# A change to a kernel

A Trainium2 kernel in Tile. Each change is traced through the code before it is run; then its result is given, and at the end why.

## The inputs

From the reference program:

~~~python
kernel_name = 'mk_adj_preln_d2_adj_512_a450c2'
def setup_inputs(seed: int = 0):
    np.random.seed(seed)
    _w = jnp.asarray
    def _rec_inputs():
        import jax
        import jax.numpy as jnp
        _gk = jax.random.key(seed)
        x = -0.0002928 + 1 * jax.random.normal(jax.random.fold_in(_gk, 1), (128, 128, 512), jnp.float32)
        _a = jax.random.bernoulli(jax.random.fold_in(_gk, 2), 0.03125, (128, 128, 128))
        _a = jnp.logical_or(_a, jnp.swapaxes(_a, -1, -2))
        _a = jnp.logical_or(_a, jnp.eye(128, dtype=bool))
        _af = _a.astype(jnp.float32)
        _af = _af * jax.random.uniform(jax.random.fold_in(_gk, 3), (128, 128, 128), jnp.float32, 0.05, 1)
        adj = _af
        _nm = jnp.ones((128, 128), dtype=bool)
        nodemask = jnp.where(_nm, 1.0, 0.0).astype(jnp.float32)
        return x, adj, nodemask
    x, adj, nodemask = _rec_inputs()
    def _L0_gnn_setup():
        import jax, jax.numpy as jnp
        import numpy as np
        B, N, DIN, DOUT, K = (4, 2048, 512, 512, 3)
        key = jax.random.key(seed)
        ks = jax.random.split(key, 8)
        X = jax.random.normal(ks[0], (B, N, DIN), dtype=jnp.float32)
        A = jax.random.uniform(ks[1], (B, N, N), dtype=jnp.float32)
        Wv = jax.random.normal(ks[2], (DIN, DOUT), dtype=jnp.float32) * 0.02
        bv = jax.random.normal(ks[3], (DOUT,), dtype=jnp.float32) * 0.02
        aw = jax.random.normal(ks[4], (2 * DOUT, 1), dtype=jnp.float32) * 0.05
        ab = jax.random.normal(ks[5], (1,), dtype=jnp.float32) * 0.05
        Wk = jax.random.normal(ks[6], (K, DIN, DOUT), dtype=jnp.float32) * 0.02
        bk = jax.random.normal(ks[7], (K, DOUT), dtype=jnp.float32) * 0.02
        return {'X': X, 'A': A, 'Wv': Wv, 'bv': bv, 'aw': aw, 'ab': ab, 'Wk': Wk, 'bk': bk}
    _L0_gnn_all = _L0_gnn_setup()
    _L0_gnn_in = {k: v for k, v in _L0_gnn_all.items() if k in ('Wv', 'bv', 'aw', 'ab', 'Wk', 'bk', )}
    del _L0_gnn_all
    def _L1_gnn_setup():
        import jax, jax.numpy as jnp
        import numpy as np
        B, N, IN_DIM, ATT_DIM = (2, 8192, 512, 512)
        key = jax.random.key(seed)
        k1, k2, k3, k4 = jax.random.split(key, 4)
        X = jax.random.normal(k1, (B, N, IN_DIM), dtype=jnp.float32)
        adj = jax.random.uniform(k2, (B, N, N), dtype=jnp.float32)
        mask = jnp.ones((B, N), dtype=jnp.float32)
        Wqk = jax.random.normal(k3, (IN_DIM, 2 * ATT_DIM), dtype=jnp.float32) / np.sqrt(IN_DIM)
        Wv = jax.random.normal(k4, (IN_DIM, IN_DIM), dtype=jnp.float32) / np.sqrt(IN_DIM)
        return {'X': X, 'adj': adj, 'mask': mask, 'Wqk': Wqk, 'Wv': Wv}
    _L1_gnn_all = _L1_gnn_setup()
    _L1_gnn_in = {k: v for k, v in _L1_gnn_all.items() if k in ('Wqk', 'Wv', )}
    del _L1_gnn_all
    return {
        "x": x,
        "adj": adj,
        "nodemask": nodemask,
        "L0_gnn_Wv": _L0_gnn_in["Wv"],
        "L0_gnn_bv": _L0_gnn_in["bv"],
        "L0_gnn_aw": _L0_gnn_in["aw"],
        "L0_gnn_ab": _L0_gnn_in["ab"],
        "L0_gnn_Wk": _L0_gnn_in["Wk"],
        "L0_gnn_bk": _L0_gnn_in["bk"],
        "L1_gnn_Wqk": _L1_gnn_in["Wqk"],
        "L1_gnn_Wv": _L1_gnn_in["Wv"],
    }
~~~

## The kernel

This version passes the check below.

~~~python
from contextlib import ExitStack
import concourse.bass as bass
import concourse.tile as tile
from concourse import mybir
from concourse.masks import make_identity
from concourse._compat import with_exitstack
FP = mybir.dt.float32
AF = mybir.ActivationFunctionType
OP = mybir.AluOpType
AX = mybir.AxisListType
@with_exitstack
def kernel_body(
    ctx: ExitStack,
    tc: tile.TileContext,
    x: bass.AP,
    adj: bass.AP,
    nodemask: bass.AP,
    wv0: bass.AP,
    bv0: bass.AP,
    aw: bass.AP,
    ab: bass.AP,
    wk: bass.AP,
    bk: bass.AP,
    wqk: bass.AP,
    wv1: bass.AP,
    out: bass.AP,
):
    nc = tc.nc
    B, N, D = x.shape
    K = wk.shape[0]
    P = 128
    DC = D // P
    HC = DC // 2
    HD = D // 2
    G = 2
    S32 = 32
    Q = P // S32
    NP = B // G
    EPS = 1e-5
    assert N == P and B <= P and B % G == 0 and D == 4 * P and K == 3
    const = ctx.enter_context(tc.tile_pool(name="const", bufs=1))
    loads = ctx.enter_context(tc.tile_pool(name="loads", bufs=3))
    front = ctx.enter_context(tc.tile_pool(name="front", bufs=2))
    small = ctx.enter_context(tc.tile_pool(name="small", bufs=3))
    ps_m = ctx.enter_context(tc.tile_pool(name="ps_m", bufs=4, space=bass.MemoryType.PSUM))
    ps_t = ctx.enter_context(tc.tile_pool(name="ps_t", bufs=4, space=bass.MemoryType.PSUM))
    dram = ctx.enter_context(tc.tile_pool(name="dram", bufs=3, space=bass.MemoryType.DRAM))
    setup_ctx = ExitStack()
    setup = setup_ctx.enter_context(tc.tile_pool(name="setup", bufs=1))
    late = {}
    def bcast(ap, offset, n):
        return bass.AP(tensor=ap.tensor, offset=ap.offset + offset, ap=[[0, P], [1, n]])
    xg, ag, agb = {}, {}, {}
    def load(p):
        s = slice(p * G, (p + 1) * G)
        xg[p] = loads.tile([P, G, D], FP, name="xg")
        nc.sync.dma_start(xg[p], x[s].rearrange("b n d -> n b d"))
        ag[p] = loads.tile([P, G, N], FP, name="ag")
        nc.sync.dma_start(ag[p], adj[s].rearrange("b n m -> n b m"))
        agb[p] = loads.tile([P, G, Q, S32], FP, name="agb", bufs=2)
        v = adj[s].rearrange("g (q b) (c i) -> c b (g q) i", b=S32, i=S32)
        for c in range(Q):
            nc.gpsimd.dma_start(agb[p][c * S32:(c + 1) * S32].rearrange("p g q i -> p (g q) i"), v[c])
    nc.scalar.preload_act_table_set("natural_log_exp_and_others")
    load(0)
    e01 = setup.tile([P, HC, 2, HD], FP, name="e01")
    nm = setup.tile([B, N], FP, name="nm")
    ab_bc = setup.tile([P, 1], FP, name="ab_bc")
    wpool = setup_ctx.enter_context(tc.tile_pool(name="wpool", bufs=2))
    uctx = ExitStack()
    upool = uctx.enter_context(tc.tile_pool(name="upool", bufs=2))
    aw_bc = upool.tile([P, 2, D], FP, name="aw_bc", bufs=1)
    nc.sync.dma_start(aw_bc.rearrange("p a d -> p (a d)"), bcast(aw, 0, 2 * D))
    bv_bc = upool.tile([P, D], FP, name="bv_bc", bufs=1)
    ident = const.tile([P, P], FP, name="ident")
    make_identity(nc, ident)
    eps = const.tile([P, 1], FP, name="eps")
    nc.vector.memset(eps, EPS)
    def spread(dst, col):
        nc.tensor.transpose(dst, col.to_broadcast([P, P]), ident)
    def wqk_chunk(a, o):
        w = wpool.tile([P, DC, P], FP, name=f"w{a}")
        at = a * D + o * P
        nc.scalar.dma_start(w, wqk[:, at:at + P].rearrange("(c p) o -> p c o", p=P))
        return w
    wchunks = {o: [wqk_chunk(a, o) for a in range(2)] for o in range(2)}
    u_bc = const.tile([P, 2, D], FP, name="u_bc")
    ucol = small.tile([P, 2, DC], FP, name="ucol", bufs=1)
    ccol = small.tile([P, 2], FP, name="ccol", bufs=1)
    cz = const.tile([P, 1], FP, name="cz")
    maskT = const.tile([P, B], FP, name="maskT")
    wscale = const.tile([P, B], FP, name="wscale")
    def attention_weights():
        for c in range(DC):
            w = upool.tile([P, D], FP, name="wv0_sb")
            nc.sync.dma_start(w, wv0[c * P:(c + 1) * P])
            for a in range(2):
                junk = front.tile([P, D], FP, name="junk", bufs=1)
                nc.vector.scalar_tensor_tensor(junk, w, 1.0, aw_bc[:, a, :], op0=OP.mult,
                                               op1=OP.mult, accum_out=ucol[:, a, c:c + 1])
        nc.sync.dma_start(bv_bc, bcast(bv0, 0, D))
        nc.sync.dma_start(ab_bc, bcast(ab, 0, 1))
        nc.sync.dma_start(nm, nodemask)
        for a in range(2):
            pu = ps_t.tile([P, DC, P], FP, name="pt")
            for c in range(DC):
                spread(pu[:, c, :], ucol[:, a, c:c + 1])
            nc.scalar.copy(u_bc[:, a, :], pu.rearrange("p c i -> p (c i)"))
        for a in range(2):
            junk = front.tile([P, D], FP, name="junk", bufs=1)
            nc.vector.scalar_tensor_tensor(junk, bv_bc, 1.0, aw_bc[:, a, :],
                                           op0=OP.mult, op1=OP.mult, accum_out=ccol[:, a:a + 1])
        nc.vector.tensor_scalar(cz, ccol[:, 0:1], ccol[:, 1:2], ab_bc, op0=OP.add, op1=OP.add)
        pm = ps_t.tile([P, DC, P], FP, name="pt")
        nc.tensor.transpose(pm[:, 0, :B], nm, ident[:B, :B])
        nc.scalar.copy(maskT, pm[:, 0, :B])
        nc.scalar.activation(wscale, maskT, AF.Copy, scale=float(D) ** -0.5)
    def rows(dst, w, kh):
        for c in range(DC):
            at = c * P + kh * HC * S32
            nc.sync.dma_start(dst[c * S32:(c + 1) * S32],
                              w[at:at + HC * S32].rearrange("(f a) o -> a f o", a=S32))
    def block0(pool, name, kh, nh):
        t = pool.tile([P, K, HC, HD], FP, name=name)
        rows(t[:, 0], wk[0, :, nh * HD:(nh + 1) * HD], kh)
        for k in range(1, K):
            src = wk[k, kh * HD:(kh + 1) * HD, nh * HD:(nh + 1) * HD]
            nc.sync.dma_start(t[:, k], src.rearrange("(c p) o -> p c o", p=P))
        return t
    def combine(b11, b12, b21, b22, name, shape):
        t = [const.tile([P] + shape, FP, name=f"{name}{i}") for i in range(1, 5)]
        nc.vector.tensor_sub(t[0], b12, b11)
        nc.vector.tensor_sub(t[1], b22, t[0])
        nc.vector.tensor_sub(t[2], b22, b12)
        nc.vector.tensor_sub(t[3], b21, t[1])
        return dict(zip((5, 6, 7, 4, 1, 2, 3), t + [b11, b21, b22]))
    bsum = const.tile([P, D], FP, name="bsum")
    blocks0, right0 = {}, {}
    def stacked_weights():
        blocks0["b11"] = block0(const, "b11", 0, 0)
        blocks0["b12"] = block0(bpool, "b12", 0, 1)
        blocks0["b22"] = block0(const, "b22", 1, 1)
        blocks0["b21"] = block0(const, "b21", 1, 0)
        nc.sync.dma_start(bsum, bcast(bk, 0, D))
        for k in range(1, K):
            t = bpool.tile([P, D], FP, name="bk_bc")
            nc.sync.dma_start(t, bcast(bk, k * D, D))
            nc.vector.tensor_add(bsum, bsum, t)
    e = {(kh, nh): e01 if (kh, nh) == (0, 1) else
         const.tile([P, HC, 2, HD], FP, name=f"e{kh}{nh}") for kh in range(2) for nh in range(2)}
    right1 = {}
    def score_matrix():
        pm = [ps_m.tile([P, D], FP, name="pm") for _ in range(DC)]
        for o in range(DC):
            ws = wchunks.pop(o)
            wt = []
            for a in range(2):
                p = ps_t.tile([P, DC, P], FP, name="pt")
                for c in range(DC):
                    nc.tensor.transpose(p[:, c, :], ws[a][:, c, :], ident)
                t = wpool.tile([P, D], FP, name=f"wt{a}")
                if a:
                    nc.scalar.copy(t, p.rearrange("p c i -> p (c i)"))
                else:
                    nc.scalar.copy(t.rearrange("p (f c a) -> p f c a", f=Q, c=DC),
                                   p.rearrange("p c (f a) -> p f c a", f=Q))
                wt.append(t)
            if o + 2 < DC:
                wchunks[o + 2] = [wqk_chunk(a, o + 2) for a in range(2)]
            for c in range(DC):
                nc.tensor.matmul(pm[c], wt[0][:, c * P:(c + 1) * P], wt[1],
                                 start=(o == 0), stop=(o == DC - 1))
        for c in range(DC):
            for nh in range(2):
                nc.scalar.copy(e[c // HC, nh][:, c % HC, 0, :], pm[c][:, nh * HD:(nh + 1) * HD])
    def norm_relu(src, name, pool):
        mv = small.tile([P, G, 2], FP, name="mv")
        for j in range(G):
            st = small.tile([P, 6], FP, name="st")
            nc.vector.bn_stats(st, src[:, j, :])
            nc.vector.bn_aggr(mv[:, j, :], st)
        mean, var = mv[:, :, 0], mv[:, :, 1]
        r = small.tile([P, 6, G], FP, name="r")
        nc.scalar.activation(r[:, 0], var, AF.Ln, bias=eps)
        nc.scalar.activation(r[:, 1], r[:, 0], AF.Exp, scale=-0.5)
        nc.vector.tensor_mul(r[:, 2], r[:, 1], r[:, 1])
        nc.vector.scalar_tensor_tensor(r[:, 3], var, EPS, r[:, 2], op0=OP.add, op1=OP.mult)
        nc.vector.tensor_scalar(r[:, 4], r[:, 3], -0.5, 1.5, op0=OP.mult, op1=OP.add)
        rs = small.tile([P, 2, G], FP, name="rs")
        nc.vector.tensor_mul(rs[:, 0], r[:, 1], r[:, 4])
        nc.vector.scalar_tensor_tensor(rs[:, 1], mean, -1.0, rs[:, 0], op0=OP.mult, op1=OP.mult)
        h = pool.tile([P, G, D], FP, name=name)
        for j in range(G):
            nc.scalar.activation(h[:, j, :], src[:, j, :], AF.Relu,
                                 bias=rs[:, 1, j:j + 1], scale=rs[:, 0, j:j + 1])
        return h
    cols = [const.tile([P, S32], FP, name=f"col{i}") for i in range(6)]
    for t in cols:
        nc.gpsimd.memset(t, 0.0)
    H, HV, S, PZ, X, SX, AT, T, TT, X1, H2, X2, SX2 = ({} for _ in range(13))
    def norm0(p):
        if p + 1 < NP and p + 1 not in xg:
            load(p + 1)
        h = H[p] = norm_relu(xg[p], "h", front)
        HV[p] = by_blocks(h)
    def score_sums(p):
        h = H[p]
        s = S[p] = cols[p % 3]
        for j in range(G):
            for a in range(2):
                junk = front.tile([P, D], FP, name="junk", bufs=1)
                nc.vector.scalar_tensor_tensor(junk, h[:, j, :], 1.0, u_bc[:, a, :], op0=OP.mult,
                                               op1=OP.mult, accum_out=s[:, a * G + j:a * G + j + 1])
        PZ[p] = spread_pair(s, "pz", p > 0)
    def by_blocks(h):
        hd = dram.tile([G, P, D], FP, name="hd")
        nc.sync.dma_start(hd.rearrange("g n d -> n g d"), h)
        hv = front.tile([P, G, Q, P], FP, name="hv")
        v = hd.rearrange("g (q b) (c i) -> c b (g q) i", b=S32, i=P)
        for c in range(DC):
            nc.sync.dma_start(hv[c * S32:(c + 1) * S32].rearrange("p g q i -> p (g q) i"), v[c])
        return hv
    def transposed(hv, dst):
        for j in range(G):
            nc.vector.transpose(dst[:, j].rearrange("p f (n b) -> p f n b", n=Q),
                                hv[:, j].rearrange("p n (f a) -> p f n a", f=Q))
    def spread_pair(col, name, by_dma):
        if by_dma:
            t = small.tile([P, S32], FP, name=f"{name}t", bufs=1)
            nc.vector.transpose(t, col)
            d = dram.tile([G, Q, S32], FP, name=f"{name}d")
            for j in range(G):
                nc.gpsimd.dma_start(d[j], t[j::S32])
            dst = front.tile([P, G, N], FP, name=name, bufs=1)
            nc.gpsimd.dma_start(dst.rearrange("p g n -> p (g n)"), bcast(d, 0, G * N))
            return dst
        pz = ps_t.tile([P, DC, P], FP, name="pt")
        for j in range(G):
            spread(pz[:, j, :], col[:, j:j + 1])
        return pz[:, :G]
    def attention(p, room):
        a, s, pz = ag.pop(p), S.pop(p), PZ.pop(p)
        z = room.rearrange("p (g n) -> p g n", g=G)
        for j in range(G):
            nc.vector.tensor_scalar(z[:, j, :], pz[:, j, :], s[:, G + j:G + j + 1], cz, op0=OP.add, op1=OP.add)
        nc.vector.scalar_tensor_tensor(z, z, 0.2, z, op0=OP.mult, op1=OP.max)
        ex = z
        nc.scalar.activation(ex, z, AF.Exp)
        d = small.tile([P, 2, G], FP, name="d")
        for j in range(G):
            nc.vector.scalar_tensor_tensor(ex[:, j, :], ex[:, j, :], 1.0, a[:, j, :], op0=OP.mult,
                                           op1=OP.mult, accum_out=d[:, 0, j:j + 1])
        nc.vector.tensor_scalar(d[:, 0], d[:, 0], 1e-12, None, op0=OP.add)
        nc.vector.reciprocal(d[:, 1], d[:, 0])
        t = T[p] = front.tile([P, G, N], FP, name="t", bufs=1)
        for j in range(G):
            nc.vector.tensor_scalar(t[:, j, :], ex[:, j, :], d[:, 1, j:j + 1], None, op0=OP.mult)
        AT[p] = front.tile([P, G, N], FP, name="aT", bufs=3)
        nc.vector.transpose(AT[p].rearrange("p g n -> p (g n)"),
                            agb.pop(p).rearrange("p g q i -> p (g q i)"))
        for j in range(G):
            b = p * G + j
            nc.scalar.activation(AT[p][:, j, :], AT[p][:, j, :], AF.Copy, scale=maskT[:, b:b + 1])
    def t_transposed(p):
        t, tt = T.pop(p), front.tile([P, G, 2, N], FP, name="tt", bufs=1)
        pt = ps_t.tile([P, DC, P], FP, name="pt")
        for j in range(G):
            nc.tensor.transpose(pt[:, j, :], t[:, j, :], ident)
        nc.scalar.copy(tt[:, :, 0, :], pt[:, :G, :])
        pt = ps_t.tile([P, DC, P], FP, name="pt")
        for j in range(G):
            nc.tensor.matmul(pt[:, j, :], t[:, j, :], tt[:, j, 0, :], start=True, stop=True)
        nc.scalar.copy(tt[:, :, 1, :], pt[:, :G, :])
        TT[p] = tt
    def propagate(p):
        h, tt = H.pop(p), TT.pop(p)
        for j in range(G):
            for kh in range(2):
                pt = ps_t.tile([P, HC, 2, N], FP, name="pt")
                for c in range(HC):
                    at = (kh * HC + c) * P
                    nc.tensor.matmul(pt[:, c].rearrange("p k n -> p (k n)"), h[:, j, at:at + P],
                                     tt[:, j].rearrange("p k n -> p (k n)"), start=True, stop=True)
                nc.scalar.copy(X[p][:, 1:3, j, kh].rearrange("p k c n -> p c k n"), pt)
    def left_sums(a, pool, name, width):
        s = pool.tile([P, 4] + width, FP, name=name, bufs=1)
        nc.vector.tensor_add(s[:, 0], a[1, 0], a[1, 1])
        nc.vector.tensor_sub(s[:, 1], s[:, 0], a[0, 0])
        nc.vector.tensor_sub(s[:, 2], a[0, 0], a[1, 0])
        nc.vector.tensor_sub(s[:, 3], a[0, 1], s[:, 1])
        return dict(zip((5, 6, 7, 3, 1, 2, 4),
                        [s[:, 0], s[:, 1], s[:, 2], s[:, 3], a[0, 0], a[0, 1], a[1, 1]]))
    def products(left, right):
        def product(bank, i, first):
            _, n, m = left[i].shape
            chunks = [(k, c) for k in range(n) for c in range(m // P)]
            for at, (k, c) in enumerate(chunks):
                r = right[i][:, k, c]
                nc.tensor.matmul(bank[:, :r.shape[-1]], left[i][:, k, c * P:(c + 1) * P], r,
                                 start=(first and at == 0), stop=(at == len(chunks) - 1),
                                 skip_group_check=True)
        return product
    def prepare0(p):
        a = {(j, kh): X[p][:, :, j, kh].rearrange("p k c n -> p k (c n)")
             for j in range(G) for kh in range(2)}
        SX[p] = left_sums(a, front, "sx", [K, HD])
    def strassen0(p, steps):
        product = products(SX.pop(p), right0)
        X.pop(p)
        lo, hi = bsum[:, :HD], bsum[:, HD:]
        hb = X1[p] = front.tile([P, G, D], FP, name="x1", bufs=3)
        s = front.tile([P, 4, HD], FP, name="s0", bufs=1)
        ba, bb, bc = (ps_m.tile([P, D], FP, name="pm") for _ in range(3))
        a, b, c = ba[:, :HD], bb[:, :HD], bc[:, :HD]
        product(ba, 1, True)
        nc.vector.tensor_add(s[:, 0], a, hi)
        nc.vector.tensor_add(s[:, 1], a, lo)
        product(bb, 6, True)
        nc.vector.tensor_add(s[:, 2], b, s[:, 1])
        steps[0]()
        product(bc, 7, True)
        steps[1](s[:, 1])
        product(bb, 5, False)
        nc.vector.tensor_add(s[:, 3], b, s[:, 0])
        nc.vector.tensor_add(hb[:, 1, HD:], c, s[:, 3])
        steps[2]()
        end(s[:, 3, :G])
        product(ba, 2, False)
        nc.vector.tensor_add(hb[:, 0, :HD], a, lo)
        product(bb, 3, False)
        nc.vector.tensor_add(hb[:, 0, HD:], b, s[:, 0])
        product(bc, 4, False)
        nc.vector.tensor_add(hb[:, 1, :HD], c, s[:, 2])
        xs = xg.pop(p)
        for j in range(G):
            nc.vector.scalar_tensor_tensor(hb[:, j, :], hb[:, j, :], 0.0, xs[:, j, :],
                                           op0=OP.max, op1=OP.add)
    def strassen1(p, ahead):
        product = products(SX2.pop(p), R1)
        X2.pop(p)
        yv = late["p"].tile([P, G, 2, 2, HD], FP, name="yv")
        o = [[yv[:, j, nh].rearrange("p k d -> p (k d)") for nh in range(2)] for j in range(G)]
        s = late["p"].tile([P, 3, D], FP, name="s1")
        a, b, c = (ps_m.tile([P, D], FP, name="pm") for _ in range(3))
        product(a, 1, True)
        nc.scalar.copy(s[:, 0], a)
        product(b, 6, True)
        nc.vector.tensor_add(s[:, 1], b, s[:, 0])
        product(c, 7, True)
        agg = [aggregate(p, 0)]
        product(b, 5, False)
        nc.vector.tensor_add(s[:, 2], b, s[:, 0])
        nc.vector.tensor_add(o[1][1], c, s[:, 2])
        if ahead < NP:
            score_sums(ahead)
        product(a, 2, False)
        nc.scalar.copy(o[0][0], a)
        agg.append(aggregate(p, 1))
        H2.pop(p), AT.pop(p)
        product(b, 3, False)
        nc.vector.tensor_add(o[0][1], b, s[:, 0])
        product(c, 4, False)
        nc.vector.tensor_add(o[1][0], c, s[:, 1])
        return yv, scores(p, yv, agg)
    def aggregate(p, j):
        pa = ps_t.tile([P, D], FP, name="pt")
        nc.tensor.matmul(pa, AT[p][:, j, :], H2[p][:, j, :], start=True, stop=True)
        return pa
    def scores(p, yv, agg):
        w = cols[3 + p % 3]
        for j in range(G):
            junk = front.tile([P, D], FP, name="junk", bufs=1)
            b = p * G + j
            nc.vector.scalar_tensor_tensor(
                junk.rearrange("p (k d) -> p k d", k=2), agg[j].rearrange("p (k d) -> p k d", k=2),
                wscale[:, b:b + 1], yv[:, j, :, 0, :], op0=OP.mult, op1=OP.mult,
                accum_out=w[:, j:j + 1])
        return w
    def finish(peak, p, yv, ws, pw):
        w = ws[:, :6 * G].rearrange("p (k g) -> p k g", g=G)
        nc.vector.tensor_reduce(peak, pw, AX.X, OP.max, negate=True)
        for j in range(G):
            ej = front.tile([P, N], FP, name="ej")
            nc.scalar.activation(ej, pw[:, j, :], AF.Exp, bias=peak[:, j:j + 1],
                                 accum_out=w[:, 2, j:j + 1])
        nc.vector.tensor_add(w[:, 3], w[:, 0], peak)
        nc.scalar.activation(w[:, 4], w[:, 3], AF.Exp)
        nc.vector.reciprocal(w[:, 5], w[:, 2])
        nc.vector.tensor_mul(w[:, 3], w[:, 4], w[:, 5])
        x1 = X1.pop(p)
        for j in range(G):
            o = x1[:, j, :].rearrange("p (k d) -> p k d", k=2)
            nc.vector.scalar_tensor_tensor(o, yv[:, j, :, 1, :], w[:, 3, j:j + 1], o,
                                           op0=OP.mult, op1=OP.add)
        nc.sync.dma_start(out[p * G:(p + 1) * G].rearrange("b n d -> n b d"), x1)
    def begin(p):
        X[p] = front.tile([P, K, G, 2, HC, N], FP, name="x")
        transposed(HV.pop(p), X[p][:, 0].rearrange("p j h c n -> p j (h c) n"))
    norm0(0)
    attention_weights()
    score_sums(0)
    attention(0, front.tile([P, D], FP, name="junk", bufs=1)[:, :G * N])
    uctx.close()
    bpool = setup_ctx.enter_context(tc.tile_pool(name="bpool", bufs=1))
    score_matrix()
    stacked_weights()
    t_transposed(0)
    begin(0)
    propagate(0)
    prepare0(0)
    right0.update(combine(name="t", shape=[K, HC, HD], **blocks0))
    norm0(1)
    score_sums(1)
    for kh in range(2):
        for nh in range(2):
            rows(e[kh, nh][:, :, 1, :], wv1[:, nh * HD:(nh + 1) * HD], kh)
    R1 = None
    ends = []
    def end(peak=None):
        while ends:
            finish(small.tile([P, G], FP, name="peak") if peak is None else peak, *ends.pop())
    for p in range(NP + 1):
        if p < NP:
            if p + 1 < NP:
                n = p + 1
                steps = (lambda: begin(n), lambda room: attention(n, room), lambda: t_transposed(n))
            else:
                steps = (lambda *_: None,) * 3
            strassen0(p, steps)
            if p + 1 < NP:
                propagate(p + 1)
        else:
            end()
        if p == 0:
            right1.update(combine(e[0, 0], e[0, 1], e[1, 0], e[1, 1], "f", [HC, 2, HD]))
            setup_ctx.close()
            R1 = {i: t.rearrange("p (s c) k o -> p s c (k o)", s=1) for i, t in right1.items()}
            late["p"] = ctx.enter_context(tc.tile_pool(name="late", bufs=1))
        if p < NP:
            H2[p] = norm_relu(X1[p], "h2", late["p"])
            hv2 = by_blocks(H2[p])
        if p + 2 < NP:
            norm0(p + 2)
        if p > 0:
            yv, w = strassen1(p - 1, p + 2)
        elif p + 2 < NP:
            score_sums(p + 2)
        if p + 1 < NP:
            prepare0(p + 1)
        if p > 0:
            ends.append((p - 1, yv, w, spread_pair(w, "pw", p < NP)))
        if p < NP:
            X2[p] = late["p"].tile([P, G, 2, HC, N], FP, name="x2")
            transposed(hv2, X2[p].rearrange("p j h c n -> p j (h c) n"))
            a = {(j, kh): X2[p][:, j, kh:kh + 1].rearrange("p k c n -> p k (c n)")
                 for j in range(G) for kh in range(2)}
            SX2[p] = left_sums(a, late["p"], "sx2", [1, HD])
    end()
_INS = ['x', 'adj', 'nodemask', 'L0_gnn_Wv', 'L0_gnn_bv', 'L0_gnn_aw', 'L0_gnn_ab', 'L0_gnn_Wk',
        'L0_gnn_bk', 'L1_gnn_Wqk', 'L1_gnn_Wv']
def kernel(**inputs):
    import numpy as _np
    import concourse.bacc as _bacc
    import concourse.tile as _tile
    from concourse import mybir as _mybir
    from concourse.bass_utils import run_bass_kernel_spmd as _run
    nc = _bacc.Bacc("TRN2", target_bir_lowering=False, num_devices=1)
    arrays, args = {}, []
    for name in _INS:
        a = _np.ascontiguousarray(inputs[name])
        arrays[f"in_{name}_dram"] = a
        args.append(nc.dram_tensor(f"in_{name}_dram", a.shape, _mybir.dt.from_np(a.dtype), kind="ExternalInput").ap())
    args.append(nc.dram_tensor("out_0_dram", inputs['x'].shape, _mybir.dt.float32, kind="ExternalOutput").ap())
    with _tile.TileContext(nc) as tc:
        kernel_body(tc, *args)
    r = _run(nc, [arrays], core_ids=[0])
    return r.results[0]["out_0_dram"]
~~~

## The check

Each version is built for the chip and then run in the instruction-level simulator with its race detector on. The run must end, and the outputs must be finite and agree with the reference within bounds. A version can fail by a data race, a semaphore race, a deadlock, NaN or inf, wrong values, a read of memory that it has not written, or a refusal by the build. The simulator fills memory that was never written with NaN and refuses most reads of bytes that still belong to an earlier tile. Tile gives a tile its slot at its first write; tiles of one tag take their slots in the order in which the code first writes them, while other ready work may be reordered; a deadlock over slots is found when the kernel is built. The race detector takes semaphore waits and drains, with what follows from them, as order. Queue order serves between TensorE's matmuls and transposes, except in the row-tile case below; on another engine it does not order a compute instruction's write after an earlier compute instruction's read, whatever the distance. It also counts as data races, when nothing orders them, two engines on one PSUM bank and 32-partition quadrant, reads included; two matmuls from different row tiles of one tiling mode into one bank and quadrant; and two Pool instructions in which different Q7 cores both read or both write the same 16 partitions, the cores being counted from each operand's start partition. A wait on an engine's compute instruction covers its earlier compute instructions. Most reads of SBUF or PSUM bytes last written under another tensor's name are refused, padding included.

## Change 1, to the kernel above

~~~diff
--- before.py
+++ after.py
@@ -52,30 +52,42 @@
         return bass.AP(tensor=ap.tensor, offset=ap.offset + offset, ap=[[0, P], [1, n]])
     xg, ag, agb = {}, {}, {}
     def load(p):
+        load_x(p)
+        load_agb(p)
+    def load_x(p):
         s = slice(p * G, (p + 1) * G)
         xg[p] = loads.tile([P, G, D], FP, name="xg")
         nc.sync.dma_start(xg[p], x[s].rearrange("b n d -> n b d"))
         ag[p] = loads.tile([P, G, N], FP, name="ag")
         nc.sync.dma_start(ag[p], adj[s].rearrange("b n m -> n b m"))
+    def load_agb(p, gate=None):
+        s = slice(p * G, (p + 1) * G)
         agb[p] = loads.tile([P, G, Q, S32], FP, name="agb", bufs=2)
+        if gate is not None:
+            nc.gpsimd.tensor_copy(agb[p][:, 0, 0, 0:1], gate)
         v = adj[s].rearrange("g (q b) (c i) -> c b (g q) i", b=S32, i=S32)
         for c in range(Q):
             nc.gpsimd.dma_start(agb[p][c * S32:(c + 1) * S32].rearrange("p g q i -> p (g q) i"), v[c])
     nc.scalar.preload_act_table_set("natural_log_exp_and_others")
-    load(0)
+    load_x(0)
     e01 = setup.tile([P, HC, 2, HD], FP, name="e01")
     nm = setup.tile([B, N], FP, name="nm")
     ab_bc = setup.tile([P, 1], FP, name="ab_bc")
+    awc = setup.tile([P, 2, DC], FP, name="awc")
+    bvc = setup.tile([P, DC], FP, name="bvc")
     wpool = setup_ctx.enter_context(tc.tile_pool(name="wpool", bufs=2))
-    uctx = ExitStack()
-    upool = uctx.enter_context(tc.tile_pool(name="upool", bufs=2))
-    aw_bc = upool.tile([P, 2, D], FP, name="aw_bc", bufs=1)
-    nc.sync.dma_start(aw_bc.rearrange("p a d -> p (a d)"), bcast(aw, 0, 2 * D))
-    bv_bc = upool.tile([P, D], FP, name="bv_bc", bufs=1)
+    b12 = setup.tile([P, K, HC, HD], FP, name="b12")
+    f = [const.tile([P, HC, 2, HD], FP, name=f"f{i}") for i in range(1, 5)]
+    wv0_sb = [f[c // 2].rearrange("p c k o -> p (c k o)")[:, c % 2 * D:(c % 2 + 1) * D]
+              for c in range(DC)]
+    aw_bc = f[2].rearrange("p c k o -> p (c k o)").rearrange("p (a d) -> p a d", a=2)
+    awr = f[3].rearrange("p c k o -> p (c k o)")[0:1]
     ident = const.tile([P, P], FP, name="ident")
     make_identity(nc, ident)
     eps = const.tile([P, 1], FP, name="eps")
     nc.vector.memset(eps, EPS)
+    ones = const.tile([P, P], FP, name="ones")
+    nc.vector.memset(ones, 1.0)
     def spread(dst, col):
         nc.tensor.transpose(dst, col.to_broadcast([P, P]), ident)
     def wqk_chunk(a, o):
@@ -83,34 +95,41 @@
         at = a * D + o * P
         nc.scalar.dma_start(w, wqk[:, at:at + P].rearrange("(c p) o -> p c o", p=P))
         return w
-    wchunks = {o: [wqk_chunk(a, o) for a in range(2)] for o in range(2)}
+    nc.scalar.dma_start(awr, aw.rearrange("n o -> o n"))
+    wchunks = {0: [wqk_chunk(a, 0) for a in range(2)]}
+    for c in range(DC):
+        nc.sync.dma_start(wv0_sb[c], wv0[c * P:(c + 1) * P])
+    wchunks[1] = [wqk_chunk(a, 1) for a in range(2)]
     u_bc = const.tile([P, 2, D], FP, name="u_bc")
     ucol = small.tile([P, 2, DC], FP, name="ucol", bufs=1)
     ccol = small.tile([P, 2], FP, name="ccol", bufs=1)
     cz = const.tile([P, 1], FP, name="cz")
     maskT = const.tile([P, B], FP, name="maskT")
     wscale = const.tile([P, B], FP, name="wscale")
-    def attention_weights():
+    def wv0_sums():
+        for a in range(2):
+            pb = ps_t.tile([P, D], FP, name="pt")
+            nc.tensor.matmul(pb, ones[0:1, :], awr[:, a * D:(a + 1) * D], start=True, stop=True)
+            nc.scalar.copy(aw_bc[:, a, :], pb)
         for c in range(DC):
-            w = upool.tile([P, D], FP, name="wv0_sb")
-            nc.sync.dma_start(w, wv0[c * P:(c + 1) * P])
             for a in range(2):
                 junk = front.tile([P, D], FP, name="junk", bufs=1)
-                nc.vector.scalar_tensor_tensor(junk, w, 1.0, aw_bc[:, a, :], op0=OP.mult,
+                nc.vector.scalar_tensor_tensor(junk, wv0_sb[c], 1.0, aw_bc[:, a, :], op0=OP.mult,
                                                op1=OP.mult, accum_out=ucol[:, a, c:c + 1])
-        nc.sync.dma_start(bv_bc, bcast(bv0, 0, D))
-        nc.sync.dma_start(ab_bc, bcast(ab, 0, 1))
-        nc.sync.dma_start(nm, nodemask)
+    def attention_weights():
         for a in range(2):
             pu = ps_t.tile([P, DC, P], FP, name="pt")
             for c in range(DC):
                 spread(pu[:, c, :], ucol[:, a, c:c + 1])
             nc.scalar.copy(u_bc[:, a, :], pu.rearrange("p c i -> p (c i)"))
         for a in range(2):
-            junk = front.tile([P, D], FP, name="junk", bufs=1)
-            nc.vector.scalar_tensor_tensor(junk, bv_bc, 1.0, aw_bc[:, a, :],
-                                           op0=OP.mult, op1=OP.mult, accum_out=ccol[:, a:a + 1])
-        nc.vector.tensor_scalar(cz, ccol[:, 0:1], ccol[:, 1:2], ab_bc, op0=OP.add, op1=OP.add)
+            nc.vector.scalar_tensor_tensor(awc[:, a], awc[:, a], 1.0, bvc, op0=OP.mult,
+                                           op1=OP.mult, accum_out=ccol[:, a:a + 1])
+        pc = ps_t.tile([P, D], FP, name="pt")
+        for a in range(2):
+            nc.tensor.matmul(pc[:, 0:1], ones, ccol[:, a:a + 1], start=(a == 0), stop=(a == 1))
+        nc.vector.tensor_add(cz, pc[:, 0:1], ab_bc)
+    def masks():
         pm = ps_t.tile([P, DC, P], FP, name="pt")
         nc.tensor.transpose(pm[:, 0, :B], nm, ident[:B, :B])
         nc.scalar.copy(maskT, pm[:, 0, :B])
@@ -121,14 +140,13 @@
             nc.sync.dma_start(dst[c * S32:(c + 1) * S32],
                               w[at:at + HC * S32].rearrange("(f a) o -> a f o", a=S32))
     def block0(pool, name, kh, nh):
-        t = pool.tile([P, K, HC, HD], FP, name=name)
+        t = b12 if pool is None else pool.tile([P, K, HC, HD], FP, name=name)
         rows(t[:, 0], wk[0, :, nh * HD:(nh + 1) * HD], kh)
         for k in range(1, K):
             src = wk[k, kh * HD:(kh + 1) * HD, nh * HD:(nh + 1) * HD]
             nc.sync.dma_start(t[:, k], src.rearrange("(c p) o -> p c o", p=P))
         return t
-    def combine(b11, b12, b21, b22, name, shape):
-        t = [const.tile([P] + shape, FP, name=f"{name}{i}") for i in range(1, 5)]
+    def combine(b11, b12, b21, b22, t):
         nc.vector.tensor_sub(t[0], b12, b11)
         nc.vector.tensor_sub(t[1], b22, t[0])
         nc.vector.tensor_sub(t[2], b22, b12)
@@ -138,41 +156,41 @@
     blocks0, right0 = {}, {}
     def stacked_weights():
         blocks0["b11"] = block0(const, "b11", 0, 0)
-        blocks0["b12"] = block0(bpool, "b12", 0, 1)
+        blocks0["b12"] = block0(None, "b12", 0, 1)
         blocks0["b22"] = block0(const, "b22", 1, 1)
         blocks0["b21"] = block0(const, "b21", 1, 0)
-        nc.sync.dma_start(bsum, bcast(bk, 0, D))
-        for k in range(1, K):
-            t = bpool.tile([P, D], FP, name="bk_bc")
-            nc.sync.dma_start(t, bcast(bk, k * D, D))
-            nc.vector.tensor_add(bsum, bsum, t)
+    def bias():
+        pb = ps_t.tile([P, D], FP, name="pt")
+        nc.tensor.matmul(pb, ones[:K, :], bsum[:K], start=True, stop=True)
+        nc.scalar.copy(bsum, pb)
     e = {(kh, nh): e01 if (kh, nh) == (0, 1) else
          const.tile([P, HC, 2, HD], FP, name=f"e{kh}{nh}") for kh in range(2) for nh in range(2)}
     right1 = {}
-    def score_matrix():
-        pm = [ps_m.tile([P, D], FP, name="pm") for _ in range(DC)]
-        for o in range(DC):
-            ws = wchunks.pop(o)
-            wt = []
-            for a in range(2):
-                p = ps_t.tile([P, DC, P], FP, name="pt")
-                for c in range(DC):
-                    nc.tensor.transpose(p[:, c, :], ws[a][:, c, :], ident)
-                t = wpool.tile([P, D], FP, name=f"wt{a}")
-                if a:
-                    nc.scalar.copy(t, p.rearrange("p c i -> p (c i)"))
-                else:
-                    nc.scalar.copy(t.rearrange("p (f c a) -> p f c a", f=Q, c=DC),
-                                   p.rearrange("p c (f a) -> p f c a", f=Q))
-                wt.append(t)
-            if o + 2 < DC:
-                wchunks[o + 2] = [wqk_chunk(a, o + 2) for a in range(2)]
+    pms = []
+    def score_matrix(o):
+        if o == 0:
+            pms.extend(ps_m.tile([P, D], FP, name="pm") for _ in range(DC))
+        ws = wchunks.pop(o)
+        wt = []
+        for a in range(2):
+            p = ps_t.tile([P, DC, P], FP, name="pt")
             for c in range(DC):
-                nc.tensor.matmul(pm[c], wt[0][:, c * P:(c + 1) * P], wt[1],
-                                 start=(o == 0), stop=(o == DC - 1))
+                nc.tensor.transpose(p[:, c, :], ws[a][:, c, :], ident)
+            t = wpool.tile([P, D], FP, name=f"wt{a}")
+            if a:
+                nc.scalar.copy(t, p.rearrange("p c i -> p (c i)"))
+            else:
+                nc.scalar.copy(t.rearrange("p (f c a) -> p f c a", f=Q, c=DC),
+                               p.rearrange("p c (f a) -> p f c a", f=Q))
+            wt.append(t)
+        if o + 2 < DC:
+            wchunks[o + 2] = [wqk_chunk(a, o + 2) for a in range(2)]
         for c in range(DC):
-            for nh in range(2):
-                nc.scalar.copy(e[c // HC, nh][:, c % HC, 0, :], pm[c][:, nh * HD:(nh + 1) * HD])
+            nc.tensor.matmul(pms[c], wt[0][:, c * P:(c + 1) * P], wt[1],
+                             start=(o == 0), stop=(o == DC - 1))
+            if o == DC - 1:
+                for nh in range(2):
+                    nc.scalar.copy(e[c // HC, nh][:, c % HC, 0, :], pms[c][:, nh * HD:(nh + 1) * HD])
     def norm_relu(src, name, pool):
         mv = small.tile([P, G, 2], FP, name="mv")
         for j in range(G):
@@ -199,7 +217,7 @@
         nc.gpsimd.memset(t, 0.0)
     H, HV, S, PZ, X, SX, AT, T, TT, X1, H2, X2, SX2 = ({} for _ in range(13))
     def norm0(p):
-        if p + 1 < NP and p + 1 not in xg:
+        if 0 < p < NP - 1:
             load(p + 1)
         h = H[p] = norm_relu(xg[p], "h", front)
         HV[p] = by_blocks(h)
@@ -255,6 +273,9 @@
         t = T[p] = front.tile([P, G, N], FP, name="t", bufs=1)
         for j in range(G):
             nc.vector.tensor_scalar(t[:, j, :], ex[:, j, :], d[:, 1, j:j + 1], None, op0=OP.mult)
+        if p > 0:
+            transposed_adj(p)
+    def transposed_adj(p):
         AT[p] = front.tile([P, G, N], FP, name="aT", bufs=3)
         nc.vector.transpose(AT[p].rearrange("p g n -> p (g n)"),
                             agb.pop(p).rearrange("p g q i -> p (g q i)"))
@@ -397,18 +418,32 @@
         X[p] = front.tile([P, K, G, 2, HC, N], FP, name="x")
         transposed(HV.pop(p), X[p][:, 0].rearrange("p j h c n -> p j (h c) n"))
     norm0(0)
+    wv0_sums()
+    nc.sync.dma_start(bvc, bv0.rearrange("(p c) -> p c", c=DC))
+    nc.sync.dma_start(awc, aw.rearrange("(a p c) o -> p a (c o)", a=2, c=DC))
+    nc.sync.dma_start(ab_bc, bcast(ab, 0, 1))
+    nc.sync.dma_start(bsum[:K], bk)
+    score_matrix(0)
+    stacked_weights()
+    score_matrix(1)
     attention_weights()
     score_sums(0)
+    score_matrix(2)
     attention(0, front.tile([P, D], FP, name="junk", bufs=1)[:, :G * N])
-    uctx.close()
-    bpool = setup_ctx.enter_context(tc.tile_pool(name="bpool", bufs=1))
-    score_matrix()
-    stacked_weights()
+    score_matrix(3)
+    bias()
     t_transposed(0)
     begin(0)
     propagate(0)
     prepare0(0)
-    right0.update(combine(name="t", shape=[K, HC, HD], **blocks0))
+    right0.update(combine(t=[const.tile([P, K, HC, HD], FP, name=f"t{i}") for i in range(1, 5)],
+                          **blocks0))
+    load_x(1)
+    load_agb(0, u_bc[:, 0, 0:1])
+    load_agb(1)
+    transposed_adj(0)
+    nc.sync.dma_start(nm, nodemask)
+    masks()
     norm0(1)
     score_sums(1)
     for kh in range(2):
@@ -432,7 +467,7 @@
         else:
             end()
         if p == 0:
-            right1.update(combine(e[0, 0], e[0, 1], e[1, 0], e[1, 1], "f", [HC, 2, HD]))
+            right1.update(combine(e[0, 0], e[0, 1], e[1, 0], e[1, 1], f))
             setup_ctx.close()
             R1 = {i: t.rearrange("p (s c) k o -> p s c (k o)", s=1) for i, t in right1.items()}
             late["p"] = ctx.enter_context(tc.tile_pool(name="late", bufs=1))
~~~

### Trace

1. The diff, hunk by hunk.
 - `load` splits into `load_x` (tags xg, ag) and `load_agb` (tag agb, bufs 2, optional gpsimd `gate` write).
 - Only `load_x(0)` runs at the start. `awc`, `bvc` and `b12` go into `setup`; `f1..f4` go into `const`, and `wv0_sb`, `aw_bc` and `awr` are views of them. `upool` goes; `ones` is new.
 - The wv0, aw and wqk DMAs are issued early.
 - `attention_weights` splits into `wv0_sums`, `attention_weights` and `masks`; the aw broadcast and the `cz` sum go through TensorE.
 - `block0` and `combine` take given tiles; `bias` sums the rows of bk by matmul.
 - `score_matrix` becomes one call per `o`.
 - `norm0` loads p+1 only for 0 < p < NP-1.
 - `attention` is cut in two: its tail becomes `transposed_adj(p)`, called inside it only for p > 0.
 - The main sequence is reordered. At p == 0, `combine` gets `f`.

2. Views of `f`. Each `f` tile is [128, 2, 2, 256], or 1024 fp32. `wv0_sb[c]` takes f[c//2], columns c%2*512 to +512: c=0 gives f[0][0:512], c=3 gives f[1][512:1024]. `aw_bc` is the whole of f[2], and `awr` is row 0 of f[3]. Does `combine` overwrite them too early? It writes t[0..3] at p == 0, and the last readers (`wv0_sums`) are earlier in program order on the same tiles, so the tracked dependencies hold it back. Closed.

3. Broadcast of aw. `nc.tensor.matmul(pb, ones[0:1, :], awr[:, a * D:(a + 1) * D], start=True, stop=True)` contracts 1 row, with output [128,512], one bank. Row 0 of f[3] is written by the scalar-queue DMA from `aw` seen as [1,1024]. The result is aw in every partition. `ones` is memset first. `ucol` then takes eight columns, as before. Closed.

4. `cz`. `bvc[p,c]` = bv0[4p+c] and `awc[p,a,c]` = aw[512a+4p+c]; each accumulated column of `ccol` is a partial dot per partition. Two matmuls by `ones` with start at a=0 and stop at a=1 sum both halves into pc[:,0:1]. `nc.vector.tensor_add(cz, pc[:, 0:1], ab_bc)` has one PSUM input. The DMAs of bvc, awc and ab_bc are traced before `attention_weights()`. The value equals the old one.

5. `bias`. bsum[:3] receives bk [3,512]; `ones[:K, :]` against `bsum[:K]` sums three rows into 128 partitions, and the copy overwrites bsum after the matmul has read it, through pb. The first use, in `strassen0(0)`, is later. Sound.

6. `score_matrix(o)`. At o=0 four pm tiles fill ps_m's four slots. Each call writes two ps_t tiles; `wchunks[o+2]` is asked for after the transposes of chunk o, with bufs 2. o=0 pops chunk 0 and makes 2; o=1 makes 3; o=2 and o=3 make none. start holds at o=0 and stop at o=3, and each pm owns its bank, so TensorE work between the calls on other banks does not clear its bits. `PZ[0]`, a ps_t tile, stays alive across `score_matrix(2)`, which needs two more of four slots. No cycle appears.

7. `load_agb(0, u_bc[:, 0, 0:1])`. The Pool copy writes element 0 of each partition, and then four Pool-issued DMAs overwrite all 32-partition groups. The overlap is a tracked write after write. Both operands are SBUF and legal for Pool. agb has two slots: p=0 and p=1. The third, in `norm0(1)` through `load(2)`, is first written after `transposed_adj(0)` has read slot 0. Closed.

8. `norm0`. p=0 loads nothing; `load_x(1)` and `load_agb(1)` stand in the main sequence before `norm0(1)`. p=1 loads 2, p=62 loads 63, and p=63 loads none. All 64 pairs are covered once.

9. Who writes maskT before its first read? The cut in `attention` falls above `AT[p] = front.tile(...)`, so the unchanged lines after the transpose now belong to `transposed_adj`, including `nc.scalar.activation(AT[p][:, j, :], AT[p][:, j, :], AF.Copy, scale=maskT[:, b:b + 1])`. With p=0 that reads maskT columns 0 and 1.
 The sole writer is `nc.scalar.copy(maskT, pm[:, 0, :B])`, now inside `masks()`. It was formerly in `attention_weights()`, before `attention(0, ...)`.

10. The new main order is `transposed_adj(0)`, then `nc.sync.dma_start(nm, nodemask)`, then `masks()`. Does an earlier call fill maskT? `masks()` is called once only, and `attention_weights()` no longer contains the lines. `attention(0, ...)` skips the tail by `if p > 0`. So in traced order the read of maskT[:, 0:1] and [:, 1:2] comes before any write to that tile. Dependencies are recorded from access history, so this read has no producer to wait on; the later write would instead be ordered behind it. At the read, maskT holds no bytes of its own and, taking its slot at first write, has no slot yet.

11. Could the schedule rescue it? Reordering may move only ready, independent work, and the write follows the read as a write after read on the tile. No schedule places the write first. If the bytes were fetched they would be unwritten NaN, or another tile's data.

12. `wscale` also comes from `masks()`, but its first reader is `scores`, at p=1 of the main loop. `nm` is written just before `masks()`. `b12` in `setup` lives until `setup_ctx.close()`, after `combine` for layer 0 has read it. Only maskT is at fault.

13. Space. `setup` gains b12 (6144 bytes) and small tiles, while upool and bpool go; f1..f4 were already in `const` with `setup` open. Growth is small.

14. Weighing: steps 2 to 8 hold. Steps 9 to 11 give a fault certain on every schedule, the read of maskT by `transposed_adj(0)` before `masks()` has written it. The forecast is a failure by a read of memory never written; a refusal at the build over the slotless tile is the less likely naming, and NaN downstream would come only after the read.

Verdict before the run: it reads memory that it has not written, or goes out of bounds (chance of passing: 3 in 100).

### Result

The version read memory that it had not written, or went out of bounds.

~~~text
RuntimeError: Attempt to read data for sbuf tensor maskT_122 (id: 29) accessed memory that's uninitialized
~~~

## Trying a fix

Steps 9 to 11 found this. The message's `maskT_122` is the tile `maskT`, read as `scale=maskT[:, b:b + 1]` in `transposed_adj(0)` before `masks()`. The repair must put the `nm` load and `masks()` ahead of that call; `wscale` is already written before its readers.

~~~diff
--- before.py
+++ after.py
@@ -442,7 +442,7 @@
     load_agb(0, u_bc[:, 0, 0:1])
     load_agb(1)
-    transposed_adj(0)
     nc.sync.dma_start(nm, nodemask)
     masks()
+    transposed_adj(0)
     norm0(1)
     score_sums(1)
~~~

The `nm` load and the copy into `maskT` now precede the scaled activations, so each read has a tracked producer. No tile is added. `masks()` takes one `ps_t` slot, which `transposed_adj(0)` does not use, and slot 0 of `agb` is still read before `load(2)` in `norm0(1)` needs it. The remaining risk is a later fault hidden by the first, such as in the gate copy or the layer 0 products; none is visible in the printed code. Chance of passing: 90 in 100.

The patched version passed the check.

The run confirms that the missing write before the read was the fault, and that no further one shows in this check; the patched version was not run on a chip. The patch cures the fault and adds only the order that the value needs. The load and `masks()` could instead stand earlier, beside `attention_weights()`.

## Why change 1 failed

By the check, a version may not read memory that it has not written; Tile orders a read behind a write only when the write comes earlier in program order. Before the change `attention_weights()` filled the mask columns ahead of `attention(0, ...)`, so the scaling had a producer.

A chip would be harmed too (not run): by the code, `AT[0]` would be scaled by whatever SBUF held and then feed `aggregate` and the scores of the first pair.

The trace in hindsight. Steps 9 to 11 decided it, and they hold on the order of read and write. Step 13's "Growth is small" has the wrong sign: `upool` held 10240 bytes per partition and `bpool` 8192 after it, while `b12`, `awc`, `bvc` and `ones` add 6704, so the space falls. The other recounts hold: 1024 fp32 per `f` tile, 6144 bytes for `b12`, loads at p=1 to 62, first `wscale` reader at p=1.

Step 10's "has no slot yet" was drawn from the check's rule that a tile takes its slot at its first write, which does not say how a tile read earlier is placed. The message reports a read of the tile's own storage. The result settles two doubts left in steps 11 and 14: the build did not refuse, and the bytes were unwritten rather than another tile's. The patched version passed, so steps 2 to 8 and 12 hid no second failure that the check finds.

To carry over. When a function is split and its halves are called at new places, list every tile that each half reads and confirm that every write whose value it needs comes earlier in program order, above all for first-trip calls made outside the loop.
